# A change to a kernel

A Trainium2 kernel in raw Bass. Each change is traced through the code before it is run; then its result is given, and at the end why.

## The reference

~~~python
import numpy as np
import jax
import jax.numpy as jnp
def _softmax(x, axis=-1):
    return jax.nn.softmax(x, axis=axis)
def _gelu(x):
    return jax.nn.gelu(x, approximate=True)
def _silu(x):
    return jax.nn.silu(x)
def _sigmoid(x):
    return jax.nn.sigmoid(x)
def _layernorm(x, axis=-1, eps=1e-05):
    m = jnp.mean(x, axis=axis, keepdims=True)
    v = jnp.var(x, axis=axis, keepdims=True)
    return (x - m) / jnp.sqrt(v + eps)
def _scatter_add(tgt, idx, src, axis=0):
    return tgt.at[idx].add(src)
def _segment_sum(src, seg, n):
    return jax.ops.segment_sum(src, seg, n)
kernel_name = 'mk_macaron_d1_jaxref_r8_efb70e'
def setup_inputs(seed: int=0):
    np.random.seed(seed)
    _w = jnp.asarray
    def _L0_attn_setup():
        import jax, jax.numpy as jnp
        import numpy as np
        B, S, D_IN, D_OUT = (4, 256, 128, 128)
        key = jax.random.key(seed)
        k1, k2, k3, k4 = jax.random.split(key, 4)
        scale = 1.0 / np.sqrt(D_IN)
        return {'x': jax.random.normal(k1, (B, S, D_IN), dtype=jnp.float32), 'W_q': jax.random.normal(k2, (D_IN, D_OUT), dtype=jnp.float32) * scale, 'W_k': jax.random.normal(k3, (D_IN, D_OUT), dtype=jnp.float32) * scale, 'W_v': jax.random.normal(k4, (D_IN, D_OUT), dtype=jnp.float32) * scale}
    _L0_attn_in = _L0_attn_setup()
    def _L0_ffn_setup():
        import jax, jax.numpy as jnp
        import numpy as np
        BLOCK = 16
        _GRID = jnp.array([0.0, 0.5, 1.0, 1.5, 2.0, 3.0, 4.0, 6.0], dtype=jnp.float32)
        _MID = jnp.array([0.25, 0.75, 1.25, 1.75, 2.5, 3.5, 5.0], dtype=jnp.float32)
        def fp4_quant_dequant(x):
            shape = x.shape
            xb = x.reshape(shape[:-1] + (shape[-1] // BLOCK, BLOCK))
            scale = jnp.max(jnp.abs(xb), axis=-1, keepdims=True) / 6.0
            scale = jnp.maximum(scale, jnp.float32(1e-12))
            xn = xb / scale
            idx = jnp.searchsorted(_MID, jnp.abs(xn))
            q = _GRID[idx] * jnp.sign(xn) * scale
            return q.reshape(shape)
        def fp4_linear(x, w):
            xq = fp4_quant_dequant(x)
            wq = fp4_quant_dequant(w)
            return jnp.einsum('bsk,nk->bsn', xq, wq)
        key = jax.random.key(seed)
        k1, k2, k3, k4 = jax.random.split(key, 4)
        H, I = (128, 352)
        x = jax.random.normal(k1, (4, 512, H), dtype=jnp.float32)
        w_gate = jax.random.normal(k2, (I, H), dtype=jnp.float32) * 0.02
        w_up = jax.random.normal(k3, (I, H), dtype=jnp.float32) * 0.02
        w_down = jax.random.normal(k4, (H, I), dtype=jnp.float32) * 0.02
        return {'x': x, 'w_gate': w_gate, 'w_up': w_up, 'w_down': w_down}
    _L0_ffn_in = _L0_ffn_setup()
    _d = {'L0_attn_x': _L0_attn_in['x'], 'L0_attn_W_q': _L0_attn_in['W_q'], 'L0_attn_W_k': _L0_attn_in['W_k'], 'L0_attn_W_v': _L0_attn_in['W_v'], 'L0_ffn_w_gate': _L0_ffn_in['w_gate'], 'L0_ffn_w_up': _L0_ffn_in['w_up'], 'L0_ffn_w_down': _L0_ffn_in['w_down']}
    _x0 = _d['L0_attn_x']
    _d['L0_attn_x'] = jax.random.normal(jax.random.fold_in(jax.random.key(seed), 1), (8, 512, 128), dtype=_x0.dtype)
    del _x0
    return _d
def reference(L0_attn_x, L0_attn_W_q, L0_attn_W_k, L0_attn_W_v, L0_ffn_w_gate, L0_ffn_w_up, L0_ffn_w_down):
    def _L0_attn_ref(x, W_q, W_k, W_v):
        import jax, jax.numpy as jnp
        import numpy as np
        B, S, D_IN, D_OUT = (4, 256, 128, 128)
        q = x @ W_q
        k = x @ W_k
        v = x @ W_v
        inv_sqrt_d = 1.0 / jnp.sqrt(jnp.asarray(k.shape[-1], dtype=q.dtype))
        scores = jnp.einsum('bqd,bkd->bqk', q, k) * inv_sqrt_d
        n = x.shape[1]
        causal_mask = jnp.triu(jnp.ones((n, n), dtype=bool), k=1)
        scores = jnp.where(causal_mask, -jnp.inf, scores)
        attn = jax.nn.softmax(scores, axis=-1)
        return jnp.einsum('bqk,bkd->bqd', attn, v)
    def _L0_ffn_ref(x, w_gate, w_up, w_down):
        import jax, jax.numpy as jnp
        import numpy as np
        BLOCK = 16
        _GRID = jnp.array([0.0, 0.5, 1.0, 1.5, 2.0, 3.0, 4.0, 6.0], dtype=jnp.float32)
        _MID = jnp.array([0.25, 0.75, 1.25, 1.75, 2.5, 3.5, 5.0], dtype=jnp.float32)
        def fp4_quant_dequant(x):
            shape = x.shape
            xb = x.reshape(shape[:-1] + (shape[-1] // BLOCK, BLOCK))
            scale = jnp.max(jnp.abs(xb), axis=-1, keepdims=True) / 6.0
            scale = jnp.maximum(scale, jnp.float32(1e-12))
            xn = xb / scale
            idx = jnp.searchsorted(_MID, jnp.abs(xn))
            q = _GRID[idx] * jnp.sign(xn) * scale
            return q.reshape(shape)
        def fp4_linear(x, w):
            xq = fp4_quant_dequant(x)
            wq = fp4_quant_dequant(w)
            return jnp.einsum('bsk,nk->bsn', xq, wq)
        gate = fp4_linear(x, w_gate)
        y = fp4_linear(x, w_up)
        h = jax.nn.silu(gate) * y
        return fp4_linear(h, w_down)
    x = L0_attn_x
    x = x + 0.5 * _L0_ffn_ref(_layernorm(x, axis=-1), L0_ffn_w_gate, L0_ffn_w_up, L0_ffn_w_down)
    x = x + _L0_attn_ref(_layernorm(x, axis=-1), L0_attn_W_q, L0_attn_W_k, L0_attn_W_v)
    x = x + 0.5 * _L0_ffn_ref(_layernorm(x, axis=-1), L0_ffn_w_gate, L0_ffn_w_up, L0_ffn_w_down)
    return x
_drawn_inputs = setup_inputs
def setup_inputs(seed=0):
    import zlib
    import numpy as np
    out = dict(_drawn_inputs(seed))
    spreads = {}
    factors = {'L0_ffn_w_gate': 5.753, 'L0_ffn_w_up': 5.591, 'L0_ffn_w_down': 5.614}
    for name, (base, spread) in spreads.items():
        noise = np.random.default_rng([zlib.crc32(name.encode()), seed]).standard_normal(out[name].shape)
        drawn = base * np.exp(spread * noise) if base else spread * noise
        out[name] = jnp.asarray(drawn.astype(out[name].dtype))
    for name, factor in factors.items():
        out[name] = (out[name] * factor).astype(out[name].dtype)
    return out
~~~

## The kernel

This version passes the check below. Parts that the changes do not touch are left out, as marked.

~~~python
from contextlib import ExitStack
import concourse.bass as bass
from concourse import mybir
F32 = mybir.dt.float32
BF16 = mybir.dt.bfloat16
ALU = mybir.AluOpType
ACT = mybir.ActivationFunctionType
AX = mybir.AxisListType
P = 128
BLOCK = 16
EPS = 1e-5
LEAST_SCALE = 1e-12
ROUND_SQUARE = 0.19 * 2.0 ** 22
ROUND_BASE = 1.125 * 2.0 ** 22
TIE_DOWN = 1.0 + 2.0 ** -21
def macaron_kernel(nc, x, W_q, W_k, W_v, w_gate, w_up, w_down, out):
    B, SEQ, D = x.shape
    F = w_gate.shape[0]
    T = SEQ // P
    NB = D // BLOCK
    FB = F // BLOCK
    FC = -(-F // P)
    FLAST = F - (FC - 1) * P
    WR = 88
    WC = F // WR
    PAIRS = 2
    AHEAD = 5
    assert D == P and T == 4 and WR * WC == F and T * NB + 1 == 33 and 2 * FB == 44
    x_v = x.rearrange("b (t p) d -> p (b t) d", p=P)
    out_v = out.rearrange("b (t p) d -> p (b t) d", p=P)
    with ExitStack() as ctx:
        def sb(name, shape, dt=F32):
            return ctx.enter_context(nc.sbuf_tensor(name, shape, dt))
        def bank(name):
            return ctx.enter_context(nc.psum_tensor(name, [P, 512], F32))
        def sem(name):
            return ctx.enter_context(nc.semaphore(name))
        resid = sb("resid", [P, B * T, D])
        ident = sb("ident", [P, P])
        ident_b = sb("ident_b", [P, P], BF16)
        causal = sb("causal", [P, P], BF16)
        minus_half = sb("minus_half", [P, T])
        minus_one = sb("minus_one", [P, T])
        eps = sb("eps", [P, T])
        round_base = sb("round_base", [P, 1])
        function_of_constant = sb("function_of_constant", [P, T])
        w_raw = [sb("w_gate_raw", [P, WC * D]), sb("w_up_raw", [P, WC * D]), sb("w_down_raw", [P, F])]
        w_amax = sb("w_amax", [P, 3, WC * NB])
        w_nscale = sb("w_nscale", [P, 3, WC * NB])
        w_down_scale = sb("w_down_scale", [P, 3, WC * NB])
        w_inv = sb("w_inv", [P, 3, WC * NB])
        w_v4 = sb("w_v4", [P, 3, 512])
        w_sq = sb("w_sq", [P, 3, 512], BF16)
# ... lines 54 to 59 left out
        w_qk = sb("w_qk", [P, P])
# ... lines 61 to 79 left out
        h_nscale = sb("h_nscale", [P, 2, 2 * FB])
        h_inv = sb("h_inv", [P, 2, 2 * FB])
        h_v4 = sb("h_v4", [P, 2, 2 * F])
        h_sum = sb("h_sum", [P, 2, 2 * F])
        h_ngrid = sb("h_ngrid", [P, 2, 2 * F])
        hq = sb("hq", [P, 2, 2, FC * P])
        hqT = sb("hqT", [P, 2, FC * P])
        an_scaled = sb("an_scaled", [P, T, D])
        an = sb("an", [P, T, D])
        anT = sb("anT", [P, 2, T * P])
        aqT = sb("aqT", [P, 2, T * P])
        av = sb("av", [P, 2, T, D])
        nmax = sb("nmax", [P, T])
        probs = sb("probs", [P, 2, T * P])
        rowsum = sb("rowsum", [P, 2, T])
        rinv = sb("rinv", [P, 2, T])
        probsT = sb("probsT", [P, 2, T * P])
        b_x = bank("b_x")
        b_g = ctx.enter_context(nc.psum_tensor("b_g", [P, 2, 512], F32))
        b_u = ctx.enter_context(nc.psum_tensor("b_u", [P, 2, 512], F32))
        b_s = ctx.enter_context(nc.psum_tensor("b_s", [P, 2, 512], F32))
        b_d = bank("b_d")
        s_x0 = sem("x0_loaded")
        s_x1 = sem("x1_loaded")
        s_x2 = sem("x_rest_loaded")
        s_w = [sem("w_gate_loaded"), sem("w_up_loaded"), sem("w_down_loaded")]
        s_wqkv = sem("wqkv_loaded")
        s_const = sem("constants_made")
        s_table = sem("tables_loaded")
# ... lines 109 to 119 left out
        s_qkc = sem("w_qk_copied")
# ... lines 121 to 157 left out
        s_nmax = sem("nmax_ready")
        s_exp = sem("probs_ready")
# ... lines 160 to 170 left out
            def __init__(self, name):
                self.stats = sb(f"{name}_stats", [P, T, 6])
                self.mean_var = sb(f"{name}_mean_var", [P, T, 2])
                self.nmean = sb(f"{name}_nmean", [P, T])
                self.var_eps = sb(f"{name}_var_eps", [P, T])
                self.rstd = sb(f"{name}_rstd", [P, T])
                self.nmean_rstd = sb(f"{name}_nmean_rstd", [P, T])
                self.s_stats = sem(f"{name}_stats_done")
                self.s_mean_var = sem(f"{name}_mean_var_done")
                self.s_var = sem(f"{name}_var_ready")
                self.s_rstd = sem(f"{name}_rstd_math")
                self.s_rows = sem(f"{name}_rows_ready")
# ... lines 183 to 185 left out
        def tiles(b, n=T):
            return resid[:, bass.ds(b * T, n), :]
        def steps(step, first, last):
            for k in range(first, last + 1):
                step(k, k)
        def loop(eng, step, first, last, unroll):
            with eng.Fori(first, last + 2 - unroll, unroll) as i:
                for u in range(unroll):
                    step(i + u, first + u)
# ... lines 195 to 276 left out
        def seq(k):
            return 0 <= k < B
        def pair(k):
            return 0 <= k < PAIRS * B
        def ahead(m):
            return 0 <= m < AHEAD
        def rows_to_scale(base, b, k, new_rows):
            if base == 0:
                return (b + 1, (k + 1) % 2) if new_rows and seq(k + 1) else None
            m = AHEAD + (k - 1) // 2
            return (m, m % 2) if k >= 1 and k % 2 == 1 and m < B else None
        def rows_to_normalise(base, b, k, new_rows):
            if base == 0:
                return (b + 2, k % 2) if new_rows and seq(k + 2) else None
            m = AHEAD + k // 2
            return (m, m % 2) if k >= 0 and k % 2 == 0 and m < B else None
        @block.sync
        def _(sp):
            sp.dma_start(resid[:, 0:T, :], x_v[:, 0:T, :]).then_inc(s_x0, 16)
            sp.wait_ge(s_wzero, 2)
            sp.dma_start(w_raw[0][0:WR, :].rearrange("p (c k) -> p c k", c=WC),
                         w_gate.rearrange("(c p) k -> p c k", p=WR)).then_inc(s_w[0], 16)
            sp.dma_start(w_raw[1][0:WR, :].rearrange("p (c k) -> p c k", c=WC),
                         w_up.rearrange("(c p) k -> p c k", p=WR)).then_inc(s_w[1], 16)
            sp.dma_start(resid[:, T:2 * T, :], x_v[:, T:2 * T, :]).then_inc(s_x1, 16)
            sp.dma_start(w_raw[2][:, :], w_down).then_inc(s_w[2], 16)
            sp.dma_start(resid[:, 2 * T:, :], x_v[:, 2 * T:, :]).then_inc(s_x2, 16)
            for n, w in enumerate((W_q, W_k, W_v)):
                sp.dma_start(qkv_raw[:, n, :], w).then_inc(s_wqkv, 16)
            with sp.Fori(0, B - 3) as b:
                sp.wait_ge(s_ffn, b + B + 1)
                sp.dma_start(out_v[:, bass.ds(b * T, T), :], tiles(b)).then_inc(s_out, 16)
            sp.wait_ge(s_before_last, 1)
            sp.dma_start(out_v[:, (B - 2) * T:(B - 1) * T, :], tiles(B - 2)).then_inc(s_out, 16)
            sp.wait_ge(s_ffn, 2 * B - 2)
            sp.dma_start(out_v[:, (B - 3) * T:(B - 2) * T, :], tiles(B - 3)).then_inc(s_out, 16)
            for part, (t, n) in enumerate(((0, 2), (2, 1), (3, 1))):
                at = (B - 1) * T + t
                sp.wait_ge(s_last, part + 1)
                sp.dma_start(out_v[:, at:at + n, :], resid[:, at:at + n, :]).then_inc(s_out, 16)
            sp.wait_ge(s_out, 16 * (B + 2))
        @block.gpsimd
        def _(pool):
            g = nc.gpsimd
            g.memset(w_raw[0][:, :], 0.0).then_inc(s_wzero, 1)
            g.memset(w_raw[1][:, :], 0.0).then_inc(s_wzero, 1)
            g.memset(minus_half[:, :], -0.5).then_inc(s_const, 1)
            g.memset(round_base[:, :], ROUND_BASE).then_inc(s_const, 1)
            g.memset(minus_one[:, :], -1.0).then_inc(s_const, 1)
            g.memset(eps[:, :], EPS).then_inc(s_const, 1)
            g.memset(ident[:, :], 0.0).then_inc(s_const, 1)
            g.memset(ident_b[:, :], 0.0).then_inc(s_const, 1)
            g.memset(causal[:, :], 0.0).then_inc(s_const, 1)
            g.memset(hq[:, :, :, F:], 0.0).then_inc(s_const, 1)
            pool.wait_ge(s_const, 8)
            for m in (ident, ident_b):
                g.affine_select(out=m[:, :], in_=m[:, :], compare_op=ALU.not_equal, fill=1.0, base=0,
                                pattern=[[-1, P]], channel_multiplier=1).then_inc(s_const, 1)
            g.affine_select(out=causal[:, :], in_=causal[:, :], compare_op=ALU.is_ge, fill=-3.0e38, base=0,
                            pattern=[[-1, P]], channel_multiplier=1).then_inc(s_const, 1)
            def w_quotient(m):
                n = F if m == 2 else WC * D
                pool.wait_ge(s_wmath, 3 * m + 3)
                g.tensor_tensor(w_v4[:, m, 0:n].rearrange("p (n k) -> p n k", k=BLOCK),
                                w_raw[m][:, 0:n].rearrange("p (n k) -> p n k", k=BLOCK),
                                w_inv[:, m, 0:n // BLOCK].unsqueeze(2).to_broadcast([P, n // BLOCK, BLOCK]),
                                ALU.mult).then_inc(s_wv, 1)
            def w_rescale(m):
                n = F if m == 2 else WC * D
                pool.wait_ge(s_wround, 2 * m + 2)
                g.tensor_tensor(w_q4[:, m, 0:n].rearrange("p (n k) -> p n k", k=BLOCK),
                                w_v4[:, m, 0:n].rearrange("p (n k) -> p n k", k=BLOCK),
                                w_nscale[:, m, 0:n // BLOCK].unsqueeze(2).to_broadcast([P, n // BLOCK, BLOCK]),
                                ALU.mult).then_inc(s_wq4, 1)
            def weights(piece, m=0):
                if piece == "quotient":
                    w_quotient(m)
                elif piece == "rescale":
                    w_rescale(m)
            def inv_std(norm, n, start):
                pool.wait_ge(norm.s_mean_var, n + 1)
                if not start:
                    pool.wait_ge(norm.s_rows, n)
                g.tensor_tensor(norm.var_eps[:, :], norm.mean_var[:, :, 1], eps[:, :], ALU.add).then_inc(norm.s_var, 1)
                g.tensor_tensor(norm.nmean[:, :], norm.mean_var[:, :, 0], minus_one[:, :], ALU.mult).then_inc(norm.s_var, 1)
                pool.wait_ge(norm.s_var, 2 * n + 1)
                g.tensor_tensor(norm.rstd[:, :], norm.var_eps[:, :], minus_half[:, :],
                                ALU.pow).then_inc(norm.s_rstd, 1)
                pool.wait_ge(norm.s_var, 2 * n + 2)
                pool.wait_ge(norm.s_rstd, 2 * n + 1)
                g.tensor_tensor(norm.nmean_rstd[:, :], norm.nmean[:, :], norm.rstd[:, :],
                                ALU.mult).then_inc(norm.s_rstd, 1)
            def an_normalise(b):
                pool.wait_ge(att_norm.s_rstd, 2 * b + 2)
                g.tensor_tensor(an_scaled[:, :, :], tiles(b), att_norm.rstd[:, :].unsqueeze(2).to_broadcast([P, T, D]),
                                ALU.mult).then_inc(s_anscaled, 1)
                pool.wait_ge(s_anscaled, b + 1)
                g.tensor_tensor(an[:, :, :], an_scaled[:, :, :],
                                att_norm.nmean_rstd[:, :].unsqueeze(2).to_broadcast([P, T, D]),
                                ALU.add).then_inc(att_norm.s_rows, 1)
            def x_quotient(n, par):
                pool.wait_ge(s_xinv, n + 1)
                g.tensor_tensor(x_v4[:, :].rearrange("p (n k) -> p n k", k=BLOCK),
                                xn[:, par, :, :].rearrange("p t (n k) -> p (t n) k", k=BLOCK),
                                x_inv[:, 0:T * NB].unsqueeze(2).to_broadcast([P, T * NB, BLOCK]),
                                ALU.mult).then_inc(s_xv, 1)
            def x_add_magic(n):
                pool.wait_ge(s_xmagic, n + 1)
                pool.wait_ge(s_xgrid, n)
                g.tensor_tensor(x_sum[:, :], x_magic[:, :], x_v4[:, :], ALU.add).then_inc(s_xsum, 1)
            def x_rescale(n, to):
                pool.wait_ge(s_xgrid, n + 1)
                pool.wait_ge(s_xscale, n + 1)
                g.tensor_tensor(to.rearrange("p t (n k) -> p (t n) k", k=BLOCK),
                                x_ngrid[:, :].rearrange("p (n k) -> p n k", k=BLOCK),
                                x_nscale[:, 0:T * NB].unsqueeze(2).to_broadcast([P, T * NB, BLOCK]),
                                ALU.mult).then_inc(s_xq, 1)
            def h_quotient(n, j):
                pool.wait_ge(s_hinv, n + 1)
                g.tensor_tensor(h_v4[:, j, :].rearrange("p (n k) -> p n k", k=BLOCK),
                                hid[:, j, :, :].rearrange("p t (n k) -> p (t n) k", k=BLOCK),
                                h_inv[:, j, :].unsqueeze(2).to_broadcast([P, 2 * FB, BLOCK]),
                                ALU.mult).then_inc(s_hv, 1)
            def last_h_quotient(n):
                pool.wait_ge(s_hinv, n + 1)
                for t in range(2):
                    g.tensor_tensor(h_v4[:, 1, t * F:(t + 1) * F].rearrange("p (n k) -> p n k", k=BLOCK),
                                    hid[:, 1, t, :].rearrange("p (n k) -> p n k", k=BLOCK),
                                    h_inv[:, 1, t * FB:(t + 1) * FB].unsqueeze(2).to_broadcast([P, FB, BLOCK]),
                                    ALU.mult).then_inc(s_hv, 1)
            def h_rescale(n, j, start, some=(0, 1)):
                pool.wait_ge(s_hgrid, n + 1)
                pool.wait_ge(s_hns, n + 1)
                if not start:
                    pool.wait_ge(s_hT, 2 * n - 2)
                for t in some:
                    g.tensor_tensor(hq[:, j, t, 0:F].rearrange("p (n k) -> p n k", k=BLOCK),
                                    h_ngrid[:, j, t * F:(t + 1) * F].rearrange("p (n k) -> p n k", k=BLOCK),
                                    h_nscale[:, j, t * FB:(t + 1) * FB].unsqueeze(2)
                                    .to_broadcast([P, FB, BLOCK]), ALU.mult).then_inc(s_hq, 1)
            def add_down(b):
                pool.wait_ge(s_dout, b + 1)
                g = nc.gpsimd
                g.tensor_tensor(tiles(b), tiles(b), down_out[:, :, :], ALU.add).then_inc(s_ffn, 1)
# ... lines 421 to 489 left out
        def _(act):
            s = nc.scalar
            def load_table(function):
                s.activation(function_of_constant[:, :], minus_half[:, :], function).then_inc(s_table, 1)
            act.wait_ge(s_const, 1)
            load_table(ACT.Silu)
            def w_square(m):
                act.wait_ge(s_wv, m + 1)
                n = F if m == 2 else WC * D
                s.activation(w_sq[:, m, 0:n], w_v4[:, m, 0:n], ACT.Square, scale=ROUND_SQUARE ** 0.5).then_inc(s_wsq, 1)
            def w_copy(m):
                act.wait_ge(s_wT, m + 1)
                if m < 2:
                    s.activation(wguT[:, m, :], b_g[:, m, 0:F], ACT.Copy).then_inc(s_wcopy, 1)
                else:
                    s.activation(wdT[:, 0:FC - 1, :], b_s[:, 0, 0:(FC - 1) * P].rearrange("p (c n) -> p c n", n=P),
                                 ACT.Copy, scale=0.5).then_inc(s_wcopy, 1)
                    s.activation(wdT[0:FLAST, FC - 1, :], b_s[0:FLAST, 0, (FC - 1) * P:FC * P],
                                 ACT.Copy, scale=0.5).then_inc(s_wcopy, 1)
            def x_normalise(n, b, par, some=range(T)):
                act.wait_ge(ffn_norm.s_rstd, 2 * n + 2)
                for t in some:
                    last = s.activation(xn[:, par, t, :], resid[:, bass.ds(b * T + t, 1), :], ACT.Identity,
                                        bias=ffn_norm.nmean_rstd[:, t:t + 1], scale=ffn_norm.rstd[:, t:t + 1])
                if some[-1] == T - 1:
                    last.then_inc(ffn_norm.s_rows, 1)
            def x_scales(n):
                act.wait_ge(s_xb, 2 * n + 2)
                act.wait_ge(s_xq, n)
                s.activation(x_nscale[:, :].rearrange("p (a c) -> p a c", c=3), x_down_scale[:, :, 0:3], ACT.Copy,
                             scale=-1.0 / TIE_DOWN).then_inc(s_xscale, 1)
            def h_scales(n, j, start):
                act.wait_ge(s_hmath, 2 * n + 2)
                if not start:
                    act.wait_ge(s_hq, 2 * n - 2)
                s.activation(h_nscale[:, j, :], h_down_scale[:, j, :], ACT.Copy, scale=-1.0 / TIE_DOWN).then_inc(s_hns, 1)
            def x_square(n):
                act.wait_ge(s_xv, n + 1)
                s.activation(x_sq[:, :], x_v4[:, :], ACT.Square, scale=ROUND_SQUARE ** 0.5).then_inc(s_xsq, 1)
            def x_square_in_bank(n):
                act.wait_ge(s_xv, n + 1)
                act.wait_ge(s_xqT, n)
                act.wait_ge(s_xgrid, n)
                s.activation(b_x[:, :], x_v4[:, :], ACT.Square, scale=ROUND_SQUARE ** 0.5).then_inc(s_xmagic, 1)
            def x_round_number(n, squares):
                act.wait_ge(s_xsq, squares)
                act.wait_ge(s_xgrid, n)
                s.activation(x_magic[:, :], x_sq[:, :], ACT.Identity, bias=round_base[:, :]).then_inc(s_xmagic, 1)
            def x_copy(n, par, start):
                act.wait_ge(s_xT, n + 1)
                if not start:
                    act.wait_ge(s_up, 2 * n - 2)
                s.activation(xqT[:, par, :], b_x[:, :], ACT.Copy).then_inc(s_xqT, 1)
            def silu(n, j, start):
                act.wait_ge(s_gate, n + 1)
                if not start:
                    act.wait_ge(s_h, n - 1)
                s.activation(sg[:, j, :, :], b_g[:, :, 0:F], ACT.Silu).then_inc(s_silu, 1)
            def h_square(n, j, bank):
                act.wait_ge(s_hv, n + 1)
                if bank == "weights":
                    act.wait_ge(s_wcopy, 4)
                elif bank == "scores":
                    act.wait_ge(s_exp, 4 * B)
                else:
                    act.wait_ge(s_hgrid, n)
                s.activation(b_s[:, :, 0:F], h_v4[:, j, :].rearrange("p (t f) -> p t f", t=2), ACT.Square,
                             scale=ROUND_SQUARE ** 0.5).then_inc(s_hsq, 1)
            def last_h_square(n):
                for t in range(2):
                    act.wait_ge(s_hv, n + 1 + t)
                    s.activation(b_u[:, t, 0:F], h_v4[:, 1, t * F:(t + 1) * F], ACT.Square,
                                 scale=ROUND_SQUARE ** 0.5).then_inc(s_hsq, 1)
            def h_copy(n, start):
                for t in range(2):
                    act.wait_ge(s_hT, 2 * n + t + 1)
                    if not start:
                        act.wait_ge(s_down, 2 * n - 1 + t)
                    s.activation(hqT[:, t, :], b_g[:, t, 0:FC * P], ACT.Copy).then_inc(s_hqT, 1)
            def ffn_finish(n, b, signal):
                act.wait_ge(s_down, 4 * n + 4)
                s.activation(tiles(b), b_d[:, :].rearrange("p (t d) -> p t d", t=T), ACT.Copy).then_inc(signal, 1)
            def down_copy(n):
                act.wait_ge(s_down, 4 * n + 4)
                act.wait_ge(s_ffn, n)
                s.activation(down_out[:, :, :], b_d[:, :].rearrange("p (t d) -> p t d", t=T), ACT.Copy).then_inc(s_dout, 1)
            def ffn(base):
                def step(b, k, new_rows=True, parts=(0, 1, 2)):
                    g = base + b
                    start = base == 0
# ... lines 580 to 622 left out
            def weights(piece, m=0):
                if piece == "table for feed-forward":
                    act.wait_ge(s_table, 1)
                    load_table(ACT.Silu)
                elif piece == "square":
                    w_square(m)
                elif piece == "copy":
                    w_copy(m)
                elif piece == "qk":
                    act.wait_ge(s_qkT, 1)
                    s.activation(qkT[:, :, :], b_d[:, 0:2 * P].rearrange("p (m n) -> p m n", n=P),
                                 ACT.Copy).then_inc(s_qkTc, 1)
                elif piece == "qk product":
                    act.wait_ge(s_qk, 1)
                    s.activation(w_qk[:, :], b_d[:, 0:P], ACT.Copy, scale=float(D) ** -0.5).then_inc(s_qkc, 1)
            def probs_copy(n, i, first):
                act.wait_ge(s_pT, n + 1)
                if not first:
                    act.wait_ge(s_o, n - 1)
                w = (i + 1) * P
                s.activation(probsT[:, i % 2, 0:w], b_u[:, i % 2, 0:w], ACT.Copy).then_inc(s_pTc_act, 1)
            def att_step(b, k, parts=range(T)):
                for i in parts:
                    n = 4 * b + i
                    if seq(k):
                        act.wait_ge(s_nmax, n + 1)
                        if k > 0 or i >= 2:
                            act.wait_ge(s_pT, n - 1)
                        if i == 0 and k >= 2:
                            act.wait_ge(s_rinv, b - 1)
                        w = (i + 1) * P
                        s.activation(probs[:, i % 2, 0:w], b_s[:, i % 2, 0:w], ACT.Exp, bias=nmax[:, i:i + 1],
                                     accum_out=rowsum[:, k % 2, i:i + 1]).then_inc(s_exp, 1)
                    if seq(k + 1):
                        nxt = (k + 1) % 2
                        if i == 0:
                            act.wait_ge(s_anT, b + 2)
                            if k >= 1:
                                act.wait_ge(s_sc, 4 * b)
                                act.wait_ge(s_avp, b)
                            s.activation(anT[:, nxt, :], b_x[:, :], ACT.Copy).then_inc(s_anTc, 1)
                        if i == 1:
                            act.wait_ge(s_aq, b + 2)
                            s.activation(aqT[:, nxt, :], b_x[:, :], ACT.Copy).then_inc(s_aqT, 1)
                        if i == 3:
                            act.wait_ge(s_avp, b + 2)
                            if k >= 1:
                                act.wait_ge(s_o, 4 * b)
                            s.activation(av[:, nxt, :, :], b_x[:, :].rearrange("p (t d) -> p t d", t=T),
                                         ACT.Copy).then_inc(s_av, 1)
                    if i in (2, 3) and seq(k):
                        probs_copy(n - 1, i - 1, k == 0 and i == 2)
# ... lines 675 to 700 left out
        def _(dve):
            v = nc.vector
            v.memset(x_amax[:, T * NB:T * NB + 1], 1.0).then_inc(s_xpad, 1)
            def blocks(ap):
                return ap.rearrange("p (n k) -> p n k", k=BLOCK)
            def halves(buffer, j):
                return buffer[:, j, :].rearrange("p (t f) -> p t f", t=2)
# ... lines 708 to 720 left out
            def w_round(m):
                n = F if m == 2 else WC * D
                dve.wait_ge(s_wsq, m + 1)
                v.scalar_tensor_tensor(w_sum[:, m, 0:n], w_sq[:, m, 0:n], ROUND_BASE, w_v4[:, m, 0:n],
                                       ALU.add, ALU.add).then_inc(s_wround, 1)
                dve.wait_ge(s_wround, 2 * m + 1)
                v.scalar_tensor_tensor(w_v4[:, m, 0:n], w_sq[:, m, 0:n], ROUND_BASE, w_sum[:, m, 0:n],
                                       ALU.add, ALU.subtract).then_inc(s_wround, 1)
            def moments(norm, n, b, start):
                if not start:
                    dve.wait_ge(norm.s_rstd, 2 * n)
                for t in range(T):
                    last = v.bn_stats(norm.stats[:, t, :], resid[:, bass.ds(b * T + t, 1), :])
                last.then_inc(norm.s_stats, 1)
            def mean_variance(norm):
                for t in range(T):
                    last = v.bn_aggr(norm.mean_var[:, t, :], norm.stats[:, t, :])
                last.then_inc(norm.s_mean_var, 1)
            def x_largest(n, par):
                dve.wait_ge(ffn_norm.s_rows, n + 1)
                v.tensor_reduce(x_amax[:, 0:T * NB], xn[:, par, :, :].rearrange("p t (n k) -> p (t n) k", k=BLOCK), AX.X,
                                ALU.max, apply_absolute_value=True).then_inc(s_xb, 1)
            def x_down(n):
                dve.wait_ge(s_xb, 2 * n + 1)
                dve.wait_ge(s_xscale, n)
                v.tensor_scalar(x_down_scale[:, :, 0:3], x_amax[:, :].rearrange("p (a c) -> p a c", c=3),
                                TIE_DOWN / 6.0, LEAST_SCALE, ALU.mult, ALU.max).then_inc(s_xb, 1)
            def x_inverse(n):
                dve.wait_ge(s_xb, 2 * n + 2)
                dve.wait_ge(s_xv, n)
                v.reciprocal(x_inv[:, :].rearrange("p (a c) -> p a c", c=3),
                             x_down_scale[:, :, 0:3]).then_inc(s_xinv, 1)
            def hidden(n, j):
                dve.wait_ge(s_silu, n + 1)
                dve.wait_ge(s_up, n + 1)
                v.tensor_tensor(hid[:, j, :, :], sg[:, j, :, :], b_u[:, :, 0:F], ALU.mult).then_inc(s_h, 1)
            def h_largest(n, j):
                dve.wait_ge(s_h, n + 1)
                v.tensor_reduce(h_amax[:, j, :, 0:4],
                                hid[:, j, :, :].rearrange("p t f -> p (t f)").rearrange("p (a c k) -> p a c k", c=4, k=BLOCK), AX.X,
                                ALU.max, apply_absolute_value=True).then_inc(s_hmath, 1)
            def h_down(n, j, start):
                dve.wait_ge(s_hmath, 2 * n + 1)
                if not start:
                    dve.wait_ge(s_hns, n - 1)
                v.tensor_scalar(h_down_scale[:, j, :].rearrange("p (a c) -> p a c", c=4), h_amax[:, j, :, 0:4],
                                TIE_DOWN / 6.0, LEAST_SCALE,
                                ALU.mult, ALU.max).then_inc(s_hmath, 1)
            def h_inverse(n, j, start):
                dve.wait_ge(s_hmath, 2 * n + 2)
                if not start:
                    dve.wait_ge(s_hv, n - 1)
                v.reciprocal(h_inv[:, j, :], h_down_scale[:, j, :]).then_inc(s_hinv, 1)
            def x_take_magic(n):
                dve.wait_ge(s_xsum, n + 1)
                dve.wait_ge(s_xq, n)
                v.tensor_tensor(x_ngrid[:, :], x_magic[:, :], x_sum[:, :], ALU.subtract).then_inc(s_xgrid, 1)
            def x_add_square(n):
                dve.wait_ge(s_xmagic, n + 1)
                dve.wait_ge(s_xgrid, n)
                v.scalar_tensor_tensor(x_sum[:, :], b_x[:, :], ROUND_BASE, x_v4[:, :],
                                       ALU.add, ALU.add).then_inc(s_xsum, 1)
            def x_take_square(n):
                dve.wait_ge(s_xsum, n + 1)
                dve.wait_ge(s_xq, n)
                v.scalar_tensor_tensor(x_ngrid[:, :], b_x[:, :], ROUND_BASE, x_sum[:, :],
                                       ALU.add, ALU.subtract).then_inc(s_xgrid, 1)
            def h_add_magic(n, j):
                dve.wait_ge(s_hsq, n + 1)
                v.scalar_tensor_tensor(halves(h_sum, j), b_s[:, :, 0:F], ROUND_BASE, halves(h_v4, j),
                                       ALU.add, ALU.add).then_inc(s_hsum, 1)
            def h_take_magic(n, j, start):
                dve.wait_ge(s_hsum, n + 1)
                if not start:
                    dve.wait_ge(s_hq, 2 * n - 2)
                v.scalar_tensor_tensor(halves(h_ngrid, j), b_s[:, :, 0:F], ROUND_BASE, halves(h_sum, j),
                                       ALU.add, ALU.subtract).then_inc(s_hgrid, 1)
# ... lines 798 to 814 left out
            def finish_last():
                for done, bank, t, n in ((8 * B - 2, b_d[:, 0:2 * P], 0, 2), (8 * B - 1, b_x[:, 0:P], 2, 1),
                                         (8 * B, b_s[:, 0, 0:P], 3, 1)):
                    at = (B - 1) * T + t
                    dve.wait_ge(s_down, done)
                    v.tensor_tensor(resid[:, at:at + n, :], bank.rearrange("p (t d) -> p t d", t=n),
                                    resid[:, at:at + n, :], ALU.add).then_inc(s_last, 1)
# ... lines 822 to 877 left out
            def weights(piece, m=0):
                if piece == "quantise":
                    w_quantise(m)
                elif piece == "round":
                    w_round(m)
            def probs_copy(n, i, first):
                dve.wait_ge(s_pT, n + 1)
                if not first:
                    dve.wait_ge(s_o, n - 1)
                w = (i + 1) * P
                v.tensor_copy(probsT[:, i % 2, 0:w], b_u[:, i % 2, 0:w]).then_inc(s_pTc_dve, 1)
            def add_mixed(b, par):
                dve.wait_ge(s_o, 4 * b + 4)
                dve.wait_ge(s_rinv, b + 1)
                for t in range(T):
                    row = resid[:, bass.ds(b * T + t, 1), :].rearrange("p t d -> p (t d)")
                    last = v.scalar_tensor_tensor(row, b_g[:, par, t * P:(t + 1) * P], rinv[:, par, t:t + 1], row,
                                                  ALU.mult, ALU.add)
                last.then_inc(s_att, 1)
            def att_step(b, k, parts=range(T)):
                for i in parts:
                    n = 4 * b + i
                    if i == 0 and ahead(k - 2):
                        dve.wait_ge(ffn_norm.s_stats, B + b - 1)
                    if i == 3 and ahead(k - 1):
                        dve.wait_ge(s_att, b)
                        dve.wait_ge(ffn_norm.s_rstd, 2 * (B + b - 1))
                    if seq(k):
                        dve.wait_ge(s_sc, n + 1)
                        if k > 0:
                            dve.wait_ge(s_exp, n - 3)
                        if i == 1 and seq(k + 2):
                            dve.wait_ge(att_norm.s_stats, b + 3)
                        v.tensor_reduce(nmax[:, i:i + 1], b_s[:, i % 2, 0:(i + 1) * P], AX.X, ALU.max,
                                        negate=True).then_inc(s_nmax, 1)
                    elif i == 1 and seq(k + 2):
                        dve.wait_ge(att_norm.s_stats, b + 3)
                    if i == 0 and ahead(k - 2):
                        mean_variance(ffn_norm)
                    if i == 0 and seq(k - 1):
                        probs_copy(n - 1, 3, False)
                    elif i == 1 and seq(k):
                        probs_copy(n - 1, 0, k == 0)
                    if i == 0 and seq(k + 2):
                        dve.wait_ge(s_ffn, b + 3)
                        moments(att_norm, b + 2, b + 2, k == -2)
                    if i == 1 and seq(k + 2):
                        mean_variance(att_norm)
                    if i == 1 and seq(k - 1):
                        par = (k - 1) % 2
                        dve.wait_ge(s_exp, 4 * b)
                        if k >= 3:
                            dve.wait_ge(s_att, b - 2)
                        v.reciprocal(rinv[:, par, :], rowsum[:, par, :]).then_inc(s_rinv, 1)
                    if i == 1 and ahead(k - 3):
                        x_largest(B + b - 3, (k - 3) % 2)
# ... lines 934 to 941 left out
            def rows(base):
                def part(m, stage):
                    if base > 0:
                        return
                    if stage == "statistics":
                        dve.wait_ge((s_x0, s_x1, s_x2)[min(m, 2)], 16)
                        moments(ffn_norm, m, m, m == 0)
                        dve.wait_ge(ffn_norm.s_stats, m + 1)
                        mean_variance(ffn_norm)
                    elif stage == "scales":
                        x_largest(m, m % 2)
                        if m == 0:
                            dve.wait_ge(s_xpad, 1)
                        x_down(m)
                        x_inverse(m)
                    elif stage == "grid":
                        x_take_magic(m)
                return part
            run_layers(dve, ffn(0), rows(0), att_step, ffn(B), rows(B), weights)
        @block.tensor
        def _(pe):
            t_ = nc.tensor
            pe.wait_ge(s_const, 11)
            def w_transpose(m):
                pe.wait_ge(s_wq4, m + 1)
                if m < 2:
                    for c in range(WC):
                        last = t_.transpose(b_g[:, m, c * WR:(c + 1) * WR], w_q4[0:WR, m, c * D:(c + 1) * D],
                                            ident[0:WR, 0:WR])
                else:
                    for c in range(FC):
                        r = P if c < FC - 1 else FLAST
                        last = t_.transpose(b_s[0:r, 0, c * P:(c + 1) * P], w_q4[:, m, c * P:c * P + r], ident[:, :])
                last.then_inc(s_wT, 1)
            def weights(piece, m=0):
                if piece == "turn":
                    w_transpose(m)
                elif piece == "qk":
                    pe.wait_ge(s_wqkv, 48)
                    for m in range(2):
                        last = t_.transpose(b_d[:, m * P:(m + 1) * P], qkv_raw[:, m, :], ident[:, :])
                    last.then_inc(s_qkT, 1)
                elif piece == "qk product":
                    pe.wait_ge(s_qkTc, 1)
                    t_.matmul(b_d[:, 0:P], qkT[:, 0, :], qkT[:, 1, :], start=True, stop=True).then_inc(s_qk, 1)
            def early_rows(par):
                return lambda t: xq[:, par, t, :]
            def late_rows(b):
                return lambda t: late_xq[:, bass.ds(b * T + t, 1), :].rearrange("p t d -> p (t d)")
            def x_transpose(n, rows, start):
                pe.wait_ge(s_xq, n + 1)
                if not start:
                    pe.wait_ge(s_xqT, n)
                for t in range(T):
                    last = t_.transpose(b_x[:, t * P:(t + 1) * P], rows(t), ident[:, :])
                last.then_inc(s_xT, 1)
            def gate(n, j, g, par, bank):
                if j == 0:
                    pe.wait_ge(s_xqT, g + 1)
# ... lines 1001 to 1011 left out
                last.then_inc(s_gate, 1)
            def up(n, j, par, start):
                if not start:
                    pe.wait_ge(s_h, n)
                for t in range(2):
                    c = 2 * j + t
                    last = t_.matmul(b_u[:, t, 0:F], xqT[:, par, c * P:(c + 1) * P], wguT[:, 1, :], start=True, stop=True)
                last.then_inc(s_up, 1)
            def h_transpose(n, j, start, after_gate, last_pair=False):
                if start:
                    pe.wait_ge(s_wcopy, 4)
# ... lines 1023 to 1034 left out
            def down(n, j, g, b, k, start):
                before_last = not start and k == B - 2
                for t in range(2):
                    if j == 0 and t == 0 and isinstance(g, int) and g == 0:
                        pe.wait_ge(s_qkc, 1)
                    elif j == 0 and t == 0 and (start or k == 0):
                        pe.wait_ge(s_ffn, g)
# ... lines 1042 to 1059 left out
            def ffn(base):
                def step(b, k, new_rows=True, parts=(0, 1, 2)):
                    g = base + b
                    start = base == 0
# ... lines 1064 to 1080 left out
                        if pair(2 * k - 2):
                            h_transpose(2 * g - 2, 0, start and k == 1, seq(k))
                    if 2 in parts:
                        if seq(k + 1) and (start or k > 0):
                            x_transpose(g + 1, early_rows((k + 1) % 2) if start else late_rows(b + 1), False)
                        if pair(2 * k - 2):
                            down(2 * g - 2, 0, g - 1, b - 1, k - 1, start)
                return step
            def scores(n, i, par, b, first):
                if i == 0:
                    pe.wait_ge(s_aqT, b + 1)
                if not first:
                    pe.wait_ge(s_exp, n - 1)
                w = (i + 1) * P
                t_.matmul(b_s[:, i % 2, 0:w], aqT[:, par, i * P:(i + 1) * P], anT[:, par, 0:w], start=True, stop=False)
                t_.matmul(b_s[:, i % 2, i * P:w], ident_b[:, :], causal[:, :], start=False,
                          stop=True).then_inc(s_sc, 1)
            def copied(b, i):
                if i < 0:
                    b, i = b - 1, i + 4
                pe.wait_ge((s_pTc_dve, s_pTc_act, s_pTc_act, s_pTc_dve)[i], 2 * b + (1, 1, 2, 2)[i])
            def probs_transpose(n, i, b, first):
                pe.wait_ge(s_exp, n + 1)
                if not first:
                    copied(b, i - 2)
                for c in range(i + 1):
                    last = t_.transpose(b_u[:, i % 2, c * P:(c + 1) * P], probs[:, i % 2, c * P:(c + 1) * P],
                                        ident[:, :])
                last.then_inc(s_pT, 1)
            def mix(n, i, par, b, first):
                copied(b, i)
                if i == 0:
                    pe.wait_ge(s_av, b + 1)
                    if not first:
                        pe.wait_ge(s_att, b - 1)
                for c in range(i + 1):
                    last = t_.matmul(b_g[:, par, i * P:(i + 1) * P], probsT[:, i % 2, c * P:(c + 1) * P],
                                     av[:, par, c, :], start=(c == 0), stop=(c == i))
                last.then_inc(s_o, 1)
            def att_step(b, k, parts=range(T)):
                nxt = (k + 1) % 2
                for i in parts:
# ... lines 1123 to 1142 left out
                    if seq(k + 1):
# ... lines 1144 to 1150 left out
                        if i == 1:
                            pe.wait_ge(s_anTc, b + 2)
                            t_.matmul(b_x[:, :], w_qk[:, :], anT[:, nxt, :], start=True, stop=True).then_inc(s_aq, 1)
                        if i == 2:
                            pe.wait_ge(s_aqT, b + 2)
# ... lines 1156 to 1162 left out
            def ffn_after_attention(b, k, new_rows=True, parts=(0, 1, 2)):
                if k == 0 and 1 in parts:
                    pe.wait_ge(s_pTc_act, 2 * B)
                    pe.wait_ge(s_pTc_dve, 2 * B)
                last_ffn(b, k, new_rows, parts)
            def rows(base):
                def part(m, stage):
                    if stage == "transpose":
                        if base > 0:
                            pe.wait_ge(s_av, B)
                        x_transpose(base + m, late_rows(m) if base > 0 else early_rows(m % 2), base + m == 0)
                return part
            run_layers(pe, ffn(0), rows(0), att_step, ffn_after_attention, rows(B), weights)
_INS = ["L0_attn_x", "L0_attn_W_q", "L0_attn_W_k", "L0_attn_W_v", "L0_ffn_w_gate", "L0_ffn_w_up", "L0_ffn_w_down"]
def kernel(**inputs):
# ... lines 1178 to 1183 left out
    for name in _INS:
        a = np.ascontiguousarray(inputs[name])
        arrays[name] = a
        args.append(nc.dram_tensor(name, a.shape, mb.dt.from_np(a.dtype), kind="ExternalInput").ap())
    x = inputs["L0_attn_x"]
    out = nc.dram_tensor("out", tuple(x.shape), mb.dt.from_np(np.dtype("float32")), kind="ExternalOutput").ap()
# ... lines 1190 to 1193 left out
~~~

## The check

Each version is built for the chip and then run in the instruction-level simulator with its race detector on. The run must end, and the outputs must be finite and agree with the reference within bounds. A version can fail by a data race, a semaphore race, a deadlock, NaN or inf, wrong values, a read of memory that it has not written, or a refusal by the build. The simulator fills memory that was never written with NaN and refuses most reads of bytes that still belong to an earlier tile.

## Change 1, to the kernel above

~~~diff
--- before.py
+++ after.py
@@ -89,6 +89,8 @@
         anT = sb("anT", [P, 2, T * P])
         aqT = sb("aqT", [P, 2, T * P])
         av = sb("av", [P, 2, T, D])
+        masked = sb("masked", [P, 2, T * P])
+        above = sb("above", [P, T * P])
         nmax = sb("nmax", [P, T])
         probs = sb("probs", [P, 2, T * P])
         rowsum = sb("rowsum", [P, 2, T])
@@ -320,6 +322,7 @@
             g = nc.gpsimd
             g.memset(w_raw[0][:, :], 0.0).then_inc(s_wzero, 1)
             g.memset(w_raw[1][:, :], 0.0).then_inc(s_wzero, 1)
+            g.memset(above[:, :], 0.0).then_inc(s_table, 1)
             g.memset(minus_half[:, :], -0.5).then_inc(s_const, 1)
             g.memset(round_base[:, :], ROUND_BASE).then_inc(s_const, 1)
             g.memset(minus_one[:, :], -1.0).then_inc(s_const, 1)
@@ -908,8 +911,7 @@
                             dve.wait_ge(s_exp, n - 3)
                         if i == 1 and seq(k + 2):
                             dve.wait_ge(att_norm.s_stats, b + 3)
-                        v.tensor_reduce(nmax[:, i:i + 1], b_s[:, i % 2, 0:(i + 1) * P], AX.X, ALU.max,
-                                        negate=True).then_inc(s_nmax, 1)
+                        v.tensor_tensor_reduce(masked[:, i % 2, 0:(i + 1) * P], b_s[:, i % 2, 0:(i + 1) * P], above[:, (T - 1 - i) * P:], 1.0, 3.0e38, ALU.add, ALU.min, nmax[:, i:i + 1]).then_inc(s_nmax, 1)
                     elif i == 1 and seq(k + 2):
                         dve.wait_ge(att_norm.s_stats, b + 3)
                     if i == 0 and ahead(k - 2):
~~~

### Trace

1. The diff by hunk.
   - Hunk 1 allocates SBUF `masked` [128, 2, 512] and `above` [128, 512], both F32: 4096 + 2048 = 6144 bytes per partition.
   - Hunk 2 adds a Pool `memset` of `above` to 0.0, placed before the `minus_half` memset and incrementing `s_table` by 1.
   - Hunk 3 replaces the DVE negated max reduction of `b_s` into `nmax` by `tensor_tensor_reduce`. It reads `b_s` and `above`, writes `masked` and `nmax`, and still increments `s_nmax`.

2. Space. Growth is 6 KiB per partition. Several allocations are left out, so no total can be formed, and nothing printed shows an overflow.

3. Shapes. For i = 0, `above[:, 384:]` has 128 columns and `b_s[:, 0, 0:128]` has 128. For i = 1 both have 256, for i = 2 both 384, and for i = 3 `above[:, 0:]` gives 512. `masked[:, i % 2, 0:w]` holds 512, so every slice is in bounds. One input is in PSUM and one in SBUF, within the Trainium skill's PSUM limit of one VectorE tensor input from PSUM. Output and accumulator are F32 in SBUF. The operands are legal by those rules.

4. Who writes `above` before DVE reads it? Only the Pool memset, and no DVE line waits on `s_table`. Later Pool work reaches DVE, though: `inv_std` increments `s_rstd`, `an_normalise` increments `att_norm.s_rows`, and scores exist only after those. All of it is issued after the memset and behind `pool.wait_ge(s_const, 8)`. The skill warns that consecutive Pool instructions are no barrier between Q7 cores, so Pool order needs care. Here each core serves its own 16 partitions in turn, and a later increment needs all eight cores to finish, so each core has finished its share of the memset by then. The read is of written bytes.

5. Can `s_table` now be met by the wrong increment? ACT runs `act.wait_ge(s_const, 1)`, then `load_table(ACT.Silu)` adds 1. Later, "table for feed-forward" does `act.wait_ge(s_table, 1)`. Before the change only the first load could make that 1. Now Pool's `above` memset also makes it 1.
   - The memset precedes `minus_half`, whose increment is the first of `s_const`; by the per-core argument it has completed when `s_const` is 1. So Pool brings `s_table` to 1, and the ACT load brings it to 2.
   - The wait therefore no longer proves that ACT's first load finished. The two increments are themselves ordered, so the threshold is met by Pool's. The lost guarantee concerns two ACT writes of `function_of_constant`, a buffer with no printed reader. The place of the second load is in the left-out scheduling lines. This remains a possible semaphore fault.

6. `masked` slot reuse. `masked[:, i % 2]` is written for i = 0 and again for i = 2 by DVE alone, and no printed line reads it. Before the later write, `dve.wait_ge(s_exp, n - 3)` applies when k > 0, and `dve.wait_ge(s_sc, n + 1)` always. For k = 0, i = 2, score 2 carries `pe.wait_ge(s_exp, n - 1)`, which counts exp 0; exp 0 itself waited on `s_nmax`, so the first write has ended.

7. What value reaches `nmax`? The old line gave minus the maximum, through `negate=True`. The consumer is `s.activation(probs..., b_s..., ACT.Exp, bias=nmax[:, i:i + 1], accum_out=rowsum...)`, which computes exp(score + nmax) and so needs minus the row maximum. The new operands are scale 1.0, start 3.0e38, ops `ALU.add` and `ALU.min`: min(score + 0). There is no sign change, and `w_qk` has a positive factor `float(D) ** -0.5`, so scores are not stored negated.

8. First trip, b = 0, i = 0. PE adds `causal` through `ident_b` into `b_s[:, 0, 0:128]`, with fill -3.0e38 where the column exceeds the row. Row 0 has 127 such columns, so its minimum is about -3e38 and `nmax` = -3e38. Then exp(score - 3e38) = 0 on the allowed column, and masked columns sum below fp32 range, also giving 0. `rowsum` is 0 for rows 0 to 126. Row 127 has no masked column and gets its own minimum as bias.

9. Middle and last trips. For i = 2 the added block is columns 256 to 383, for i = 3 columns 384 to 511; each holds the fill for 127 rows. The same zeros follow in every sequence b = 0 to 7.

10. Consequence. DVE runs `v.reciprocal(rinv[:, par, :], rowsum[:, par, :])` on 0, giving inf. `add_mixed` multiplies the mixed bank, 0 for those rows, by `rinv`: 0 times inf is NaN, added into `resid`. The next layer norm carries it to the output.

11. Weighing. The missing negation yields inf and NaN on every schedule from the first sequence. The doubled use of `s_table` is a weaker rival, since its increments are ordered. Forecast: non-finite values, with a semaphore report as the alternative.

Verdict before the run: it produces NaN or inf (chance of passing: 2 in 100).

### Result

The version produced NaN or inf.

~~~text
NonfiniteError: dt.float32@b_s_set:[[1024, 128], [1, 128]]_scaled_and_biased has 8128 nonfinite elements, 49.609375%
~~~

## Trying a fix

Steps 7 and 8 found it. The 8128 elements of `b_s` are the 128 * 127 / 2 masked scores of a 128 by 128 block, 49.609375% of 16384; each biased sum overflows to minus infinity. `nmax` needs the negation; `s_table`, from step 5, needs its own count back.

~~~diff
--- before.py
+++ after.py
@@ -323,5 +323,5 @@
             g.memset(w_raw[0][:, :], 0.0).then_inc(s_wzero, 1)
             g.memset(w_raw[1][:, :], 0.0).then_inc(s_wzero, 1)
-            g.memset(above[:, :], 0.0).then_inc(s_table, 1)
+            g.memset(above[:, :], 0.0).then_inc(s_wzero, 1)
             g.memset(minus_half[:, :], -0.5).then_inc(s_const, 1)
             g.memset(round_base[:, :], ROUND_BASE).then_inc(s_const, 1)
@@ -912,5 +912,5 @@
                         if i == 1 and seq(k + 2):
                             dve.wait_ge(att_norm.s_stats, b + 3)
-                        v.tensor_tensor_reduce(masked[:, i % 2, 0:(i + 1) * P], b_s[:, i % 2, 0:(i + 1) * P], above[:, (T - 1 - i) * P:], 1.0, 3.0e38, ALU.add, ALU.min, nmax[:, i:i + 1]).then_inc(s_nmax, 1)
+                        v.tensor_tensor_reduce(masked[:, i % 2, 0:(i + 1) * P], b_s[:, i % 2, 0:(i + 1) * P], above[:, (T - 1 - i) * P:], -1.0, 3.0e38, ALU.add, ALU.min, nmax[:, i:i + 1]).then_inc(s_nmax, 1)
                     elif i == 1 and seq(k + 2):
                         dve.wait_ge(att_norm.s_stats, b + 3)
~~~

Scale -1.0 makes each entry minus its score, so the minimum is minus the row maximum and masked sums stay near -3e38, finite. The third `s_wzero` increment follows the two that `sp.wait_ge(s_wzero, 2)` counts, and `s_table` again counts only table loads. Space is unchanged. The remaining risks are a hidden race on `masked` or `above`, or a left-out use of `s_wzero`; both look small. Chance of passing: 88 in 100.

The patched version passed the check.

The run confirms the pair of edits; neither was run alone, nor was the patched version on a chip. `-1.0` cures the fault and keeps the fused reduction, giving up no part of it. "`s_table`, from step 5, needs its own count back" is not shown: no run reported `s_table`, and that it "again counts only table loads" rests partly on left-out lines. `above` stays zero and no printed line reads `masked`.

## Why change 1 failed

The bias of this exponential is meant to be minus the row maximum, which keeps its argument finite and its row sum above 0. A minimum gives that only over negated scores, whose masked entries are then large and positive. Before the change `negate=True` protected these lines: the bias was of ordinary size, and the fill plus it stayed finite.

A chip would be harmed (not run): the ScalarE page of the Trainium skill gives exp of -Inf as 0 for the masked entries, and the allowed entries have an argument near -3e38, whose exponential is 0 too, so `rowsum` is 0 in rows 0 to 126 and those rows' softmax is lost.

The trace in hindsight. The forecast was right. Steps 7 and 8 decided it, and both hold. Step 8 noted the sum below the fp32 range but passed over the -inf that it makes, so the first non-finite value is ACT's biased input, before the `reciprocal` of step 10, which the run did not reach.

Step 5's weakened `s_table` wait remains unsettled: the first message does not speak of it, and the patched version moved that increment to `s_wzero` together with the scale. Step 5's placement of the second load, and step 6's reliance on `first`, rest on left-out lines.

To carry over. When a negated-max reduction is replaced by a min, check that the scores and the mask fill have been negated too, and add the fill to the bias in fp32 to see whether the exponential's argument overflows.
